# A change to a kernel

A Trainium2 kernel in raw Bass. Each change is traced through the code before it is run; then its result is given, and at the end why.

## The reference

~~~python
import numpy as np
import jax
import jax.numpy as jnp
def _softmax(x, axis=-1):
    return jax.nn.softmax(x, axis=axis)
def _gelu(x):
    return jax.nn.gelu(x, approximate=True)
def _silu(x):
    return jax.nn.silu(x)
def _sigmoid(x):
    return jax.nn.sigmoid(x)
def _layernorm(x, axis=-1, eps=1e-05):
    m = jnp.mean(x, axis=axis, keepdims=True)
    v = jnp.var(x, axis=axis, keepdims=True)
    return (x - m) / jnp.sqrt(v + eps)
def _scatter_add(tgt, idx, src, axis=0):
    return tgt.at[idx].add(src)
def _segment_sum(src, seg, n):
    return jax.ops.segment_sum(src, seg, n)
kernel_name = 'mk_prb_d1_jaxref_r8_953e90'
def setup_inputs(seed: int=0):
    np.random.seed(seed)
    _w = jnp.asarray
    def _L0_attn_setup():
        import math
        import jax, jax.numpy as jnp
        import numpy as np
        B, S, D, H = (4, 128, 128, 16)
        HD = D // H
        EPS = 1e-05
        def _sinusoidal_encodings(length, d):
            pos = jnp.arange(length, dtype=jnp.float32)
            inv_freq = 1.0 / 10000.0 ** (jnp.arange(0.0, d, 2.0) / d)
            angles = pos[:, None] * inv_freq[None, :]
            enc = jnp.zeros((length, d), dtype=jnp.float32)
            enc = enc.at[:, 0::2].set(jnp.sin(angles))
            enc = enc.at[:, 1::2].set(jnp.cos(angles))
            return enc
        def _relative_shift(emb):
            b, h, l1, l2 = emb.shape
            padded = jnp.concatenate([jnp.zeros((b, h, l1, 1), emb.dtype), emb], axis=-1)
            padded = padded.reshape(b, h, l2 + 1, l1)
            return padded[:, :, 1:, :].reshape(b, h, l1, l2)
        key = jax.random.key(seed)
        ks = jax.random.split(key, 12)
        s = 0.02
        inp = {'x': jax.random.normal(ks[0], (B, S, D), dtype=jnp.float32), 'Wq': jax.random.normal(ks[1], (D, D), dtype=jnp.float32) * s, 'bq': jnp.zeros((D,), jnp.float32), 'Wk': jax.random.normal(ks[2], (D, D), dtype=jnp.float32) * s, 'bk': jnp.zeros((D,), jnp.float32), 'Wv': jax.random.normal(ks[3], (D, D), dtype=jnp.float32) * s, 'bv': jnp.zeros((D,), jnp.float32), 'Wpos': jax.random.normal(ks[4], (D, D), dtype=jnp.float32) * s, 'Wf': jax.random.normal(ks[5], (D, D), dtype=jnp.float32) * s, 'bf': jnp.zeros((D,), jnp.float32), 'u': jax.random.normal(ks[6], (H, HD), dtype=jnp.float32) * s, 'v': jax.random.normal(ks[7], (H, HD), dtype=jnp.float32) * s, 'gamma': jnp.ones((D,), jnp.float32), 'beta': jnp.zeros((D,), jnp.float32)}
        return inp
    _L0_attn_in = _L0_attn_setup()
    def _L0_ffn_setup():
        import jax, jax.numpy as jnp
        import numpy as np
        B, T, D, F, E, TOPK = (4, 256, 128, 344, 8, 2)
        key = jax.random.key(seed)
        k1, k2, k3, k4 = jax.random.split(key, 4)
        x = jax.random.normal(k1, (B, T, D), dtype=jnp.float32)
        W13 = jax.random.normal(k2, (E, D, 2 * F), dtype=jnp.float32) * 0.02
        W2 = jax.random.normal(k3, (E, F, D), dtype=jnp.float32) * 0.02
        Wr = jax.random.normal(k4, (D, E), dtype=jnp.float32) * 0.02
        return {'x': x, 'W13': W13, 'W2': W2, 'Wr': Wr}
    _L0_ffn_in = _L0_ffn_setup()
    _d = {'L0_attn_x': _L0_attn_in['x'], 'L0_attn_Wq': _L0_attn_in['Wq'], 'L0_attn_bq': _L0_attn_in['bq'], 'L0_attn_Wk': _L0_attn_in['Wk'], 'L0_attn_bk': _L0_attn_in['bk'], 'L0_attn_Wv': _L0_attn_in['Wv'], 'L0_attn_bv': _L0_attn_in['bv'], 'L0_attn_Wpos': _L0_attn_in['Wpos'], 'L0_attn_Wf': _L0_attn_in['Wf'], 'L0_attn_bf': _L0_attn_in['bf'], 'L0_attn_u': _L0_attn_in['u'], 'L0_attn_v': _L0_attn_in['v'], 'L0_attn_gamma': _L0_attn_in['gamma'], 'L0_attn_beta': _L0_attn_in['beta'], 'L0_ffn_W13': _L0_ffn_in['W13'], 'L0_ffn_W2': _L0_ffn_in['W2'], 'L0_ffn_Wr': _L0_ffn_in['Wr']}
    _x0 = _d['L0_attn_x']
    _d['L0_attn_x'] = jax.random.normal(jax.random.fold_in(jax.random.key(seed), 1), (8, 512, 128), dtype=_x0.dtype)
    del _x0
    return _d
def reference(L0_attn_x, L0_attn_Wq, L0_attn_bq, L0_attn_Wk, L0_attn_bk, L0_attn_Wv, L0_attn_bv, L0_attn_Wpos, L0_attn_Wf, L0_attn_bf, L0_attn_u, L0_attn_v, L0_attn_gamma, L0_attn_beta, L0_ffn_W13, L0_ffn_W2, L0_ffn_Wr):
    def _L0_attn_ref(x, Wq, bq, Wk, bk, Wv, bv, Wpos, Wf, bf, u, v, gamma, beta):
        import math
        import jax, jax.numpy as jnp
        import numpy as np
        B, S, D, H = (4, 128, 128, 16)
        HD = D // H
        EPS = 1e-05
        def _sinusoidal_encodings(length, d):
            pos = jnp.arange(length, dtype=jnp.float32)
            inv_freq = 1.0 / 10000.0 ** (jnp.arange(0.0, d, 2.0) / d)
            angles = pos[:, None] * inv_freq[None, :]
            enc = jnp.zeros((length, d), dtype=jnp.float32)
            enc = enc.at[:, 0::2].set(jnp.sin(angles))
            enc = enc.at[:, 1::2].set(jnp.cos(angles))
            return enc
        def _relative_shift(emb):
            b, h, l1, l2 = emb.shape
            padded = jnp.concatenate([jnp.zeros((b, h, l1, 1), emb.dtype), emb], axis=-1)
            padded = padded.reshape(b, h, l2 + 1, l1)
            return padded[:, :, 1:, :].reshape(b, h, l1, l2)
        b, s, d = x.shape
        mu = jnp.mean(x, axis=-1, keepdims=True)
        var = jnp.mean((x - mu) ** 2, axis=-1, keepdims=True)
        xn = (x - mu) * jax.lax.rsqrt(var + EPS) * gamma + beta
        pe = _sinusoidal_encodings(s, d)
        q = (xn @ Wq + bq).reshape(b, s, H, HD)
        k = (xn @ Wk + bk).reshape(b, s, H, HD)
        val = (xn @ Wv + bv).reshape(b, s, H, HD)
        p = (pe @ Wpos).reshape(s, H, HD)
        AC = jnp.einsum('bihd,bjhd->bhij', q + u, k)
        BD = jnp.einsum('bihd,jhd->bhij', q + v, p)
        BD = _relative_shift(BD)
        attn = jax.nn.softmax((AC + BD) / math.sqrt(d), axis=-1)
        out = jnp.einsum('bhij,bjhd->bihd', attn, val).reshape(b, s, d)
        out = out @ Wf + bf
        return out
    def _L0_ffn_ref(x, W13, W2, Wr):
        import jax, jax.numpy as jnp
        import numpy as np
        B, T, D, F, E, TOPK = (4, 256, 128, 344, 8, 2)
        b, t, d = x.shape
        xf = x.reshape(-1, d)
        n = xf.shape[0]
        logits = xf @ Wr
        probs = jax.nn.softmax(logits, axis=-1)
        top_probs, top_idx = jax.lax.top_k(probs, TOPK)
        top_probs = top_probs / top_probs.sum(axis=-1, keepdims=True)
        cw = jnp.zeros((n, E), dtype=xf.dtype).at[jnp.arange(n)[:, None], top_idx].add(top_probs)
        out = jnp.zeros_like(xf)
        for e in range(E):
            x13 = xf @ W13[e]
            x1, x3 = jnp.split(x13, 2, axis=-1)
            h = jax.nn.silu(x1) * x3
            out = out + cw[:, e:e + 1] * (h @ W2[e])
        return out.reshape(b, t, d)
    x = L0_attn_x
    xn = _layernorm(x, axis=-1)
    x = x + _L0_attn_ref(xn, L0_attn_Wq, L0_attn_bq, L0_attn_Wk, L0_attn_bk, L0_attn_Wv, L0_attn_bv, L0_attn_Wpos, L0_attn_Wf, L0_attn_bf, L0_attn_u, L0_attn_v, L0_attn_gamma, L0_attn_beta) + _L0_ffn_ref(xn, L0_ffn_W13, L0_ffn_W2, L0_ffn_Wr)
    return x
_drawn_inputs = setup_inputs
def setup_inputs(seed=0):
    import zlib
    import numpy as np
    out = dict(_drawn_inputs(seed))
    spreads = {'L0_attn_bq': (0.0, 2.0),
     'L0_attn_bk': (0.0, 2.0),
     'L0_attn_bv': (0.0, 2.0),
     'L0_attn_bf': (0.0, 0.421),
     'L0_attn_gamma': (1.0, 0.6),
     'L0_attn_beta': (0.0, 0.8)}
    factors = {'L0_attn_Wq': 8.0,
     'L0_attn_Wk': 8.0,
     'L0_attn_Wv': 8.0,
     'L0_attn_Wpos': 24.894,
     'L0_attn_u': 64.0,
     'L0_attn_v': 64.0,
     'L0_ffn_W13': 8.0,
     'L0_ffn_W2': 8.0,
     'L0_ffn_Wr': 8.0}
    for name, (base, spread) in spreads.items():
        noise = np.random.default_rng([zlib.crc32(name.encode()), seed]).standard_normal(out[name].shape)
        drawn = base * np.exp(spread * noise) if base else spread * noise
        out[name] = jnp.asarray(drawn.astype(out[name].dtype))
    for name, factor in factors.items():
        out[name] = (out[name] * factor).astype(out[name].dtype)
    return out
~~~

## The kernel

This version passes the check below. Parts that the changes do not touch are left out, as marked.

~~~python
from contextlib import ExitStack
import concourse.bass as bass
from concourse import mybir
ALU = mybir.AluOpType
ACT = mybir.ActivationFunctionType
AX = mybir.AxisListType
F32 = mybir.dt.float32
F16 = mybir.dt.float16
ds = bass.ds
P = 128
EPS = 1e-5
TOPK = 2
def build(nc, x, Wq, bq, Wk, bk, Wv, bv, Wpos, Wf, bf, u, v, gamma, beta, W13, W2, Wr, peT, ident, sel, tri, out):
    B, S, D = x.shape
    H, HD = u.shape
    E, F, _ = W2.shape
    T = S // P
    GH = 4
    NG = H // GH
    N = B * NG
    U = GH * T
    FT = -(-F // P)
    FW = [min(P, F - P * f) for f in range(FT)]
    NU = B * E // N
    SCALE = 1.0 / float(D) ** 0.5
    SLOT = P // GH
    assert D == P and S == T * P and SLOT == 4 * HD and NU == 2 and E == 8 and NG == 4
    GATE_AT = {0: (0, 0), 2: (0, 1), 6: (0, 2), 8: (1, 0), 10: (1, 1), 14: (1, 2)}
    LINEAR_AT = {1: (0, 0), 5: (0, 1), 7: (0, 2), 9: (1, 0), 13: (1, 1), 15: (1, 2)}
    DOWN_AT = {3: (1, (0, 1)), 4: (1, (2, 3)), 11: (0, (0, 1)), 12: (0, (2, 3))}
    with ExitStack() as ctx:
        def sb(name, shape, dt=F32):
            return ctx.enter_context(nc.sbuf_tensor(name, shape, dt))
# ... lines 34 to 51 stand in the diff
        rs = sb("rs", [P, U])
        turned = sb("turned", [P, D])
# ... lines 54 to 83 stand in the diff
        cols = Pb_f[:, 3 * D:3 * D + 8]
# ... lines 85 to 91 left out
        rd2 = Pb_f[:, 3 * D + 120:3 * D + 120 + T]
# ... lines 93 to 106 stand in the diff
        def j_ring(su, f):
            return (FT * su + f) % 2
# ... lines 109 to 113 left out
        RA = 3
        LT, LL, LV = 2, 3, 4
        names = """pjT pjc pjm pja v_hi v_lo thi oc ou c_in w_in0 w_in1 x_in w13_hi w13_lo w2_hi w2_lo
# ... lines 117 to 120 left out
            ac bd bdev ttr ex_d t te pv rsd oev x1d x3d thd a_d h_d hhi hlo y accs
# ... lines 122 to 127 stand in the diff
        NCONST = 17
        block = ctx.enter_context(nc.Block())
        def ge(eng, name, value):
            if isinstance(value, int) and value < 1:
                return
            eng.wait_ge(s[name] if isinstance(name, str) else name, value)
        def met(eng):
            eng.sem_inc(s["met"], 1)
# ... lines 136 to 138 left out
        def _(sp):
# ... lines 140 to 143 left out
            for r, a in enumerate((bq, bk, u, v, gamma, beta)):
                a1 = a.rearrange("h d -> (h d)") if len(a.shape) == 2 else a
# ... lines 146 to 165 stand in the diff
                if not isinstance(n, int) or n > 0:
                    ge(sp, s_bdr[g], 16 * n)
                    met(sp)
                sp.dma_start(scratch[g].rearrange("(p w) -> p w", p=P),
                             bdw[:, g % 2, :, :].rearrange("p t s -> p (t s)")).then_inc(s_bdw[g % 2], 16)
            def read_scores(n, g):
                ge(sp, s_bdw[g % 2], 16 * (2 * n + g // 2 + 1))
                met(sp)
                ge(sp, "t", U * (n - 1) + T * (g + 1))
# ... lines 175 to 188 stand in the diff
                        read_scores(n, g + RA)
# ... lines 190 to 195 stand in the diff
                body(n, False)
            body(N - 1, True)
            for b in range(B):
                ge(sp, "accs", T * (NU * NG * (E - 1) + b + 1))
                ge(sp, "pja", NG * (b + 1)) if b < B - 1 else ge(sp, "fo", 1)
                sp.dma_start(out[b].rearrange("(p t) d -> p (t d)", t=T),
                             acc[:, b, :, :].rearrange("p t d -> p (t d)")).then_inc(s_out, 16)
# ... lines 203 to 208 stand in the diff
                pool.tensor_copy(w13[:, 0, e, :], wstage[:, r, :]).then_inc(s["w13_hi"], 1)
                pool.tensor_copy(w2[:, 0, e, 0:FT - 1, :], w2stage[:, r, 0:FT - 1, :]).then_inc(s["w2_hi"], 1)
                pool.tensor_copy(w2[0:FW[-1], 0, e, FT - 1, :], w2stage[0:FW[-1], r, FT - 1, :]).then_inc(s["w2_hi"], 1)
                pool.wait_ge(s["w13_hi"], e + 1)
                pool.tensor_tensor(w13[:, 1, e, :], wstage[:, r, :], w13[:, 0, e, :], ALU.subtract).then_inc(s["w13_lo"], 1)
# ... lines 214 to 217 left out
                pool.tensor_tensor(w2[0:FW[-1], 1, e, FT - 1, :], w2stage[0:FW[-1], r, FT - 1, :],
                                   w2[0:FW[-1], 0, e, FT - 1, :], ALU.subtract).then_inc(s["w2_lo"], 1)
            for b in range(B):
# ... lines 221 to 237 stand in the diff
                pool.tensor_tensor(tmp[:, :, :], o[:, :, 0, :], o[:, :, 1, :], ALU.add).then_inc(s["ou"], 1)
# ... lines 239 to 252 left out
            def body(n, first=False, project=False):
                for i in range(U):
                    if i in LINEAR_AT:
                        split_hidden(n, *LINEAR_AT[i])
                    if i == LV and not first:
                        norm_heads(n - 1)
                    if i == GATHER_AT and project:
                        gather_tile(n)
# ... lines 261 to 273 left out
        def _(act):
# ... lines 275 to 277 left out
            act.activation(pT_h, bank[2][:, :], ACT.Copy).then_inc(s["p_hi"], 1)
            for g in range(NG):
                act.wait_ge(s["p_rep"], g + 1)
                act.activation(pall[:, g, :], bank[3 + g % 2][:, :], ACT.Copy).then_inc(s["p_all"], 1)
# ... lines 282 to 294 stand in the diff
                    ins = act.activation(v_part(b, c, 0), v_rows(c), ACT.Copy)
                ins.then_inc(s["v_hi"], 1)
            def batch(b, r, first=False):
# ... lines 298 to 308 stand in the diff
                act.activation(x2T[:, r, :].rearrange("p (q t) -> p q t", t=T),
                               bank[1][:, :].rearrange("p (t q) -> p q t", t=T),
                               ACT.Identity, bias=cols[:, 5:6], scale=cols[:, 4:5]).then_inc(s["x2Tc"], 1)
# ... lines 312 to 314 left out
            batch(1, 1)
# ... lines 316 to 331 stand in the diff
                    ge(act, s_bdw[g % 2], 16 * (2 * n + g // 2))
                ge(act, "bd", U * n + i + 1)
                act.activation(bdw[:, g % 2, t, 1:S + 1], bd_ps[:, :], ACT.Copy).then_inc(s["bdev"], 1)
# ... lines 335 to 340 left out
            def evac_hi(n, i):
# ... lines 342 to 344 left out
                act.activation(PTh[:, i % 2, :], tp_ps[i % 2][:, :], ACT.Copy).then_inc(s["thi"], 1)
            def gate(n, su, f):
                j = NU * FT * n + FT * su + f
                w = FW[f]
# ... lines 349 to 365 stand in the diff
                    elif not first:
                        evac_hi(n - 1, U + i - LT)
                    if i == TURN_AT and project:
                        evac_turned(n)
            def evac_turned(n):
# ... lines 371 to 390 stand in the diff
            ge(act, "fT", 1)
            act.activation(lastT, bank[0][:, :], ACT.Copy).then_inc(s["fTc"], 1)
        @block.tensor
        def _(pe):
            pe.wait_ge(s["c_in"], 16 * 18)
            pe.transpose(misc[:, 0:7], rows, idf[0:7, 0:7]).then_inc(s["rowsT"], 1)
            pe.matmul(bank[2][:, :], wp_sb, pe_sb, start=True, stop=True).then_inc(s["p_mm"], 1)
            pe.wait_ge(s["p_hi"], 1)
            pe.wait_ge(s["p_lo"], 1)
# ... lines 400 to 406 stand in the diff
            def batch(b, r):
                pe.wait_ge(s["nrm1"], b + 1)
                ge(pe, "xlo", b)
                for t in range(T):
                    mm = pe.transpose(bank[0][:, t * P:(t + 1) * P], xn1[:, r, t, :],
# ... lines 412 to 415 left out
                for t in range(T):
                    mm = pe.transpose(bank[1][:, t * P:(t + 1) * P], xn2[:, r, t, :],
                                      idf[:, :])
                mm.then_inc(s["x2Tm"], 1)
# ... lines 420 to 426 stand in the diff
                for c in range(T):
                    mm = pe.matmul(bank[5][:, c * D:(c + 1) * D],
                                   x2T[:, r, c * P:(c + 1) * P], wv_sb, start=True, stop=True)
                mm.then_inc(s["qkv"], 1)
                pe.wait_ge(s["xlo"], b + 1)
                terms = hi_lo_terms(4)
                for t in range(T):
                    for m, (a, w) in enumerate(terms):
                        mm = pe.matmul(misc[:, ds((b * T + t) * E, E)],
                                       xnT[:, a, ds(b, 1), t * P:(t + 1) * P].rearrange("p a s -> p (a s)"),
                                       wr_l if w else wr_h, start=(m == 0), stop=(m == 3))
                mm.then_inc(s["lgm"], 1)
            batch(0, 0)
            batch(1, 1)
# ... lines 441 to 478 stand in the diff
            def transposes(n, i):
# ... lines 480 to 482 left out
                for c in range(T):
                    mm = pe.transpose(tp_ps[i % 2][:, c * P:(c + 1) * P], bdr[:, i // T, i % T, c * P:(c + 1) * P], idf[:, :])
                mm.then_inc(s["t"], 1)
            def weighted_v(n, i):
# ... lines 487 to 492 left out
                for m, (c, pt) in enumerate(steps):
                    mm = pe.matmul(misc[:, i * 2 * HD:(i + 1) * 2 * HD], pt[:, i % 2, c * P:(c + 1) * P],
                                   vv[:, ds(n, 1), c, g, :, :].rearrange("p a k d -> p (a k d)"),
                                   start=(m == 0), stop=(m == len(steps) - 1))
                mm.then_inc(s["pv"], 1)
            def hidden(n, su, f, linear):
                j = NU * FT * n + FT * su + f
# ... lines 500 to 507 stand in the diff
                                   w13[:, wp, ds(e, 1), o + P * f:o + P * f + w].rearrange("p a m -> p (a m)"),
                                   xnT[:, xp, ds(b, 1), :].rearrange("p a s -> p (a s)"),
                                   start=(m == 0), stop=(m == 2))
                mm.then_inc(s[done], 1)
            def down(n, su, t):
                y = T * (NU * n + su) + t
                e = n // NG
# ... lines 515 to 526 stand in the diff
            def turn_tile(n):
                ge(pe, "gath", n - NG + 1)
                ge(pe, "accs", T * NU * n)
                pe.transpose(y_ps[:, 0:P], turned[:, :], idf[:, :]).then_inc(s["pjT"], 1)
# ... lines 531 to 537 stand in the diff
                        position_scores(n + 1, i)
                    if i >= LV:
                        weighted_v(n, i - LV)
                    elif not first:
                        weighted_v(n - 1, U + i - LV)
                    if i >= LT:
                        transposes(n, i - LT)
                    elif not first:
                        transposes(n - 1, U + i - LT)
                    if project and i == TURN_AT:
                        turn_tile(n)
                    if project and i == PROJECT_AT:
# ... lines 550 to 561 stand in the diff
                        hidden(n, *LINEAR_AT[i], linear=True)
                    su, tiles = DOWN_AT.get(i, (0, ()))
# ... lines 564 to 585 stand in the diff
                if i - LT < U:
# ... lines 587 to 590 left out
            for t in range(T):
                mm = pe.transpose(bank[0][:, t * P:(t + 1) * P], last[:, t, :], idf[:, :])
# ... lines 593 to 599 left out
        def _(dve):
# ... lines 601 to 621 left out
            def normed(b, src, dst, mv, sd, rd, s_sd, s_rd, s_nrm):
                ge(dve, s_sd, b + 1)
                V.reciprocal(rd, sd).then_inc(s[s_rd], 1)
                ge(dve, s_rd, b + 1)
                for t in range(T):
                    ins = V.tensor_scalar(dst(t), src(t), mv[:, t, 0:1], rd[:, t:t + 1], ALU.subtract, ALU.mult)
# ... lines 628 to 646 stand in the diff
                                bank[5][:, :].rearrange("p (c d) -> p c d", c=T),
                                bv_bc.unsqueeze(1).broadcast_to([P, T, D]), ALU.add).then_inc(s["v_c"], 1)
# ... lines 649 to 653 left out
            def batch(b, r, first=False):
# ... lines 655 to 658 left out
                normed(b, x0, x1, mv1, sd1, rd1, "sd", "rd", "nrm1")
# ... lines 660 to 670 stand in the diff
            batch(1, 1)
# ... lines 672 to 686 stand in the diff
                chain[0] += 1
                dve.wait_ge(s["selq"], chain[0])
            dve.wait_ge(s["lgm"], B)
# ... lines 690 to 706 left out
            step(V.reciprocal(rden, den))
# ... lines 708 to 717 stand in the diff
                ge(dve, "ac", k + 1)
# ... lines 719 to 748 left out
                V.tensor_tensor(h, h, x3_ps[0:w, :], ALU.mult).then_inc(s["h_d"], 1)
# ... lines 750 to 758 left out
            def add_experts(n, i, first):
                su, tiles = DOWN_AT.get(i, (0, ()))
# ... lines 761 to 763 left out
            def add_tile(n):
                ge(dve, "pjm", n - NG + 1)
# ... lines 766 to 785 stand in the diff
                        times_linear(n, *LINEAR_AT[i - 1])
                    if i == 0 and not first:
                        times_linear(n - 1, *LINEAR_AT[U - 1])
# ... lines 789 to 802 stand in the diff
            times_linear(N - 1, *LINEAR_AT[U - 1])
# ... lines 804 to 813 left out
def shape_constants(S, D, H, HD, E):
# ... lines 815 to 817 left out
    angles = pos[:, None] * inv_freq[None, :].astype(np.float32)
# ... lines 819 to 834 stand in the diff
    import concourse.bacc as _bacc
# ... lines 836 to 840 left out
    B, S, D = given['L0_attn_x'].shape
    H, HD = given['L0_attn_u'].shape
    E = given['L0_ffn_Wr'].shape[1]
# ... lines 844 to 851 left out
~~~

## The check

Each version is built for the chip and then run in the instruction-level simulator with its race detector on. The run must end, and the outputs must be finite and agree with the reference within bounds. A version can fail by a data race, a semaphore race, a deadlock, NaN or inf, wrong values, a read of memory that it has not written, or a refusal by the build. The simulator fills memory that was never written with NaN and refuses most reads of bytes that still belong to an earlier tile. The race detector takes semaphore waits and drains, with what follows from them, as order. Queue order serves between TensorE's matmuls and transposes, except in the row-tile case below; on another engine it does not order a compute instruction's write after an earlier compute instruction's read, whatever the distance. It also counts as data races, when nothing orders them, two engines on one PSUM bank and 32-partition quadrant, reads included; two matmuls from different row tiles of one tiling mode into one bank and quadrant; and two Pool instructions in which different Q7 cores both read or both write the same 16 partitions, the cores being counted from each operand's start partition. A wait on an engine's compute instruction covers its earlier compute instructions. Most reads of SBUF or PSUM bytes last written under another tensor's name are refused, padding included.

## Change 1, to the kernel above

~~~diff
--- before.py
+++ after.py
@@ -34,18 +34,19 @@
         def sem(name):
             return ctx.enter_context(nc.semaphore(name))
         scratch = nc.dram_tensor("scratch", [GH, S * (S + 1)], F32).ap()
+        records = nc.dram_tensor("records", [GH + B * H, SLOT, 3, S], F16).ap()
         acc = sb("acc", [P, B, T, D])
         xnT = sb("xnT", [P, 2, B, S], F16)
-        quT = sb("quT", [P, 2, B, S], F16)
-        qvT = sb("qvT", [P, 2, B, S], F16)
-        kT = sb("kT", [P, 2, B, S], F16)
+        quT = sb("quT", [P, 2, 2, S], F16)
+        qvT = sb("qvT", [P, 2, 2, S], F16)
+        kT = sb("kT", [P, 2, 2, S], F16)
         heads = sb("heads", [P, N, U * HD])
         vv = heads[:, :, :].bitcast(F16).rearrange("p n (c g k d) -> p n c g k d", c=T, g=GH, k=2)
         w13 = sb("w13", [P, 2, E, 2 * F], F16)
         w2 = sb("w2", [P, 2, E, FT, D], F16)
         pall = sb("pall", [P, NG, S], F16)
         idf = sb("idf", [P, P])
-        selb = sb("selb", [P, 2, 2, NG, P], F16)
+        selb = sb("selb", [P, 2, NG, P], F16)
         cw = sb("cw", [P, B * T, E])
         wf_sb = sb("wf_sb", [P, D])
         sums = sb("sums", [P, 2, U])
@@ -54,30 +55,30 @@
         nmax = sb("nmax", [P, U])
         bdr = sb("bdr", [P, GH, T, S])
         bdw = sb("bdw", [P, 2, T, S + 1])
-        qus = sb("qus", [P, S], F16)
-        qvs = sb("qvs", [P, S], F16)
-        ks = sb("ks", [P, S], F16)
+        slots = sb("slots", [P, 3, S], F16)
+        qus, ks, qvs = (slots[:, j, :] for j in range(3))
         ps = sb("ps", [P, S], F16)
         PTh = sb("PTh", [P, 2, S], F16)
         PTl = sb("PTl", [P, 2, S], F16)
         tmp = sb("tmp", [P, U, HD])
         ob = sb("ob", [P, U * 2 * HD])
         hb = sb("hb", [P, 2, S])
-        hh = sb("hh", [P, FT, S], F16)
-        hl = sb("hl", [P, FT, S], F16)
+        hh = sb("hh", [P, 2, FT, S], F16)
+        hl = sb("hl", [P, 2, FT, S], F16)
+        stage = sb("stage", [P, 4 * F + 2 * FT * D])
+        small = sb("small", [P, 2 * S])
         bank = [ctx.enter_context(nc.psum_tensor(f"bank{i}", [P, 512], F32)) for i in range(8)]
         ac_ps, y_ps, bd_ps, tp_ps, x1_ps, x3_ps, misc = bank[0], bank[1], bank[2], bank[3:5], bank[5], bank[6], bank[7]
         bdr_f = bdr[:, :, :, :].rearrange("p a t s -> p (a t s)")
         xn1 = bdr_f[:, 0:2 * S].rearrange("p (r t d) -> p r t d", r=2, t=T)
         xn2 = bdr_f[:, 2 * S:4 * S].rearrange("p (r t d) -> p r t d", r=2, t=T)
         x2T = bdr_f[:, 4 * S:6 * S].rearrange("p (r s) -> p r s", r=2)
-        bdw_f = bdw[:, :, :, :].rearrange("p a t s -> p (a t s)")
-        wstage = bdw_f[:, 0:2 * 2 * F].rearrange("p (r f) -> p r f", r=2)
-        w2stage = bdw_f[:, 4 * F:4 * F + 2 * FT * D].rearrange("p (r f d) -> p r f d", r=2, f=FT)
+        wstage = stage[:, 0:2 * 2 * F].rearrange("p (r f) -> p r f", r=2)
+        w2stage = stage[:, 4 * F:4 * F + 2 * FT * D].rearrange("p (r f d) -> p r f d", r=2, f=FT)
         Sb_f = bdr_f[:, 6 * S:8 * S]
         wq_sb, wk_sb, wv_sb, wp_sb = (Sb_f[:, i * D:(i + 1) * D] for i in range(4))
         pe_sb = Sb_f[:, 4 * D:4 * D + S]
-        Pb_f = bdr_f[:, 8 * S:10 * S]
+        Pb_f = small[:, :]
         rows = Pb_f[0:7, 0:D]
         bv_bc = Pb_f[:, D:2 * D]
         bf_bc = Pb_f[:, 2 * D:3 * D]
@@ -93,14 +94,14 @@
         tri_sb = Pb_f[:, 4 * D:4 * D + E * E].rearrange("p (e j) -> p e j", j=E)
         BT = B * T
         lg = Pb_f[:, 5 * D:5 * D + BT * E].rearrange("p (i e) -> p i e", e=E)
-        wr_h = qus[:, 0:E]
-        wr_l = qus[:, E:2 * E]
-        pT_h, pT_l = qvs[:, :], ks[:, :]
+        wr_h = ps[:, 0:E]
+        wr_l = ps[:, E:2 * E]
+        pT_h, pT_l = PTh[:, 0, :], PTl[:, 0, :]
         mx = hb[:, 0, 0:BT]
         den = hb[:, 0, 64:64 + BT]
         rden = hb[:, 0, 128:128 + BT]
         rank = hb[:, 1, 0:BT * E].rearrange("p (i e) -> p i e", e=E)
-        cmp1 = bdr_f[:, 4 * S:4 * S + BT * E * E].rearrange("p (i e j) -> p i e j", e=E, j=E)
+        cmp1 = bdr_f[:, 8 * S:8 * S + BT * E * E].rearrange("p (i e j) -> p i e j", e=E, j=E)
         cmp2 = bdr_f[:, 12 * S:12 * S + BT * E * E].rearrange("p (i e j) -> p i e j", e=E, j=E)
         last = bdr[:, 0, 0, :].rearrange("p (t d) -> p t d", t=T)
         lastT = bdr[:, 0, 1, :]
@@ -122,6 +123,8 @@
             met gath fT fTc fy fo""".split()
         s = {n: sem(n) for n in names}
         s_bdw = [sem("bd_written0"), sem("bd_written1")]
+        s_rec = [sem("records_written0"), sem("records_written1")]
+        s_slot = [sem(f"slot{g}_loaded") for g in range(GH)]
         s_bdr = [sem(f"bd_read{g}") for g in range(GH)]
         s_out = sem("out_written")
         s_w = [s["w_in0"], s["w_in1"]]
@@ -146,20 +149,57 @@
                 sp.dma_start(rows[r:r + 1, :], a1.rearrange("(a d) -> a d", a=1)).then_inc(s["c_in"], 16)
             sp.dma_start(rows[6:7, :], bq.rearrange("(a d) -> a d", a=1)).then_inc(s["c_in"], 16)
             for dst, a in ((wq_sb, Wq), (wk_sb, Wk), (wv_sb, Wv), (wp_sb, Wpos), (wf_sb[:, :], Wf), (wr_f, Wr),
-                           (pe_sb, peT), (idf[:, :], ident), (selb[:, :, :, :, :], sel)):
+                           (pe_sb, peT), (idf[:, :], ident), (selb[:, :, :, :], sel)):
                 sp.dma_start(dst, a).then_inc(s["c_in"], 16)
             sp.dma_start(bv_bc, bv.partition_broadcast(P)).then_inc(s["c_in"], 16)
             sp.dma_start(bf_bc, bf.partition_broadcast(P)).then_inc(s["c_in"], 16)
             sp.dma_start(tri_sb.rearrange("p e j -> p (e j)"), tri.partition_broadcast(P)).then_inc(s["mask"], 16)
             sp.wait_ge(s["x_in"], 16)
             load_x(1, B)
-            for e in range(E):
-                r = e % 2
+            def load_expert(e, r):
                 ge(sp, "w2_lo", e - 1)
-                sp.dma_start(wstage[:, r, :], W13[e]).then_inc(s_w[r], 16)
+                if not isinstance(e, int):
+                    met(sp)
+                sp.dma_start(wstage[:, r, :], W13[e] if isinstance(e, int) else
+                             W13[ds(e, 1)].rearrange("a p f -> p (a f)")).then_inc(s_w[r], 16)
+                w2_e = W2[ds(e, 1)].rearrange("a f d -> (a f) d")
                 sp.dma_start(w2stage[:, r, 0:FT - 1, :],
-                             W2[e, 0:(FT - 1) * P, :].rearrange("(f p) d -> p f d", p=P)).then_inc(s_w[r], 16)
-                sp.dma_start(w2stage[0:FW[-1], r, FT - 1, :], W2[e, (FT - 1) * P:F, :]).then_inc(s_w[r], 16)
+                             w2_e[0:(FT - 1) * P, :].rearrange("(f p) d -> p f d", p=P)).then_inc(s_w[r], 16)
+                sp.dma_start(w2stage[0:FW[-1], r, FT - 1, :], w2_e[(FT - 1) * P:F, :]).then_inc(s_w[r], 16)
+            def write_records(b, r):
+                for name, j, src, ahead, parts in (("qv_lo", 0, quT, GH, (0, 0, 1, 1)), ("qv_lo", 2, qvT, 0, (0, 0, 1, 1)),
+                                                   ("k_lo", 1, kT, GH, (0, 1, 0, 1))):
+                    ge(sp, name, b + 1)
+                    if not isinstance(b, int):
+                        met(sp)
+                    for c, part in enumerate(parts):
+                        sp.dma_start(records[ds(b * H + ahead, H), HD * c:HD * (c + 1), j, :],
+                                     src[:, part, r, :]).then_inc(s_rec[r], 16)
+            for r in range(2):
+                load_expert(r, r)
+            for r in range(2):
+                write_records(r, r)
+                load_expert(2 + r, r)
+            with sp.Fori(1, B // 2 - 1) as i:
+                for r in range(2):
+                    write_records(2 * i + r, r)
+                    load_expert(2 * i + 2 + r, r)
+            for r in range(2):
+                write_records(B - 2 + r, r)
+            def load_slot(n, g):
+                if not isinstance(n, int) or n >= 0:
+                    ge(sp, "bd", U * n + T * (g + 1))
+                    met(sp)
+                rows_g = slice(SLOT * g, SLOT * (g + 1))
+                known = isinstance(n, int)
+                j0, j1 = 2 if known and n < 0 else 0, 2 if known and n == N - 1 else 3
+                sp.dma_start(slots[rows_g, j0:j1, :],
+                             records[ds((n + 1) * GH + g, 1), :, j0:j1, :].rearrange("a r j s -> (a r) j s")
+                             ).then_inc(s_slot[g], 16)
+                if j1 == 3:
+                    m = (n + 1) % NG
+                    sp.dma_start(ps[rows_g, :], pall[rows_g, ds(m, 1), :].rearrange("p a s -> p (a s)")
+                                 ).then_inc(s_slot[g], 16)
             def write_scores(n, g):
                 ge(sp, "bdev", U * n + T * (g + 1))
                 met(sp)
@@ -175,14 +215,21 @@
                 met(sp)
                 sp.dma_start(bdr[:, g, :, :].rearrange("p t s -> p (t s)"),
                              scratch[g, S:S * (S + 1)].rearrange("(p w) -> p w", p=P)).then_inc(s_bdr[g], 16)
-            ge(sp, "w2_lo", E)
+            sp.wait_ge(s["p_all"], NG)
+            sp.wait_ge(s["lgm"], B)
+            for r in range(2):
+                ge(sp, s_rec[r], 16 * 12 * B // 2)
             for g in range(GH):
+                load_slot(-1, g)
+            for g in range(GH):
+                load_slot(0, g)
                 write_scores(0, g)
             ge(sp, "x2Tm", B)
             read_scores(0, 0)
+            ge(sp, "qkv", 3 * B)
+            read_scores(0, 1)
             ge(sp, "cwd", 1)
-            for g in range(1, RA):
-                read_scores(0, g)
+            read_scores(0, 2)
             def body(n, last):
                 for g in range(GH):
                     if g + RA < GH:
@@ -190,6 +237,7 @@
                     elif not last:
                         read_scores(n + 1, g + RA - GH)
                     if not last:
+                        load_slot(n + 1, g)
                         write_scores(n + 1, g)
             body(0, False)
             with sp.Fori(1, N - 1) as n:
@@ -203,6 +251,7 @@
             sp.wait_ge(s_out, 16 * B)
         @block.gpsimd
         def _(pool):
+            pool.memset(bdw[:, :, :, 0:1], 0.0).then_inc(s["zc"], 1)
             for e in range(E):
                 r = e % 2
                 pool.wait_ge(s_w[r], 48 * (e // 2 + 1))
@@ -221,17 +270,15 @@
                 pool.wait_ge(s["nrm1"], b + 1)
                 pool.tensor_tensor(acc[:, b, :, :], acc[:, b, :, :],
                                    bf_bc.unsqueeze(1).broadcast_to([P, T, D]), ALU.add).then_inc(s["accd"], 1)
-            pool.wait_ge(s["w2_lo"], E)
-            pool.memset(bdw[:, :, :, 0:1], 0.0).then_inc(s["zc"], 1)
             def split_hidden(n, su, f):
                 j = NU * FT * n + FT * su + f
                 w = FW[f]
                 ge(pool, "h_d", j + 1)
-                ge(pool, "y", T * (NU * n + su))
+                ge(pool, "y", T * (NU * (n - 1) + su + 1))
                 met(pool)
-                pool.tensor_copy(hh[0:w, f, :], hb[0:w, j_ring(su, f), :]).then_inc(s["hhi"], 1)
+                pool.tensor_copy(hh[0:w, su, f, :], hb[0:w, j_ring(su, f), :]).then_inc(s["hhi"], 1)
                 ge(pool, "hhi", j + 1)
-                pool.tensor_tensor(hl[0:w, f, :], hb[0:w, j_ring(su, f), :], hh[0:w, f, :], ALU.subtract).then_inc(s["hlo"], 1)
+                pool.tensor_tensor(hl[0:w, su, f, :], hb[0:w, j_ring(su, f), :], hh[0:w, su, f, :], ALU.subtract).then_inc(s["hlo"], 1)
             def norm_heads(n):
                 ge(pool, "oc", n + 1)
                 o = ob[:, :].rearrange("p (i k d) -> p i k d", k=2, d=HD)
@@ -282,13 +329,17 @@
             act.wait_ge(s["cols_s"], 2)
             def of_batch(a, b):
                 return a[:, 0, ds(b, 1), :].rearrange("p a s -> p (a s)")
-            def high_q(b):
+            def high_q(b, r):
+                if isinstance(b, int):
+                    ge(act, s_rec[r], 16 * 12 * (b // 2))
+                else:
+                    ge(act, s_rec[r], 8 * 12 * (b - r))
                 ge(act, "qkv", 3 * b + 1)
-                act.activation(of_batch(quT, b), bank[3][:, :], ACT.Identity, bias=cols[:, 6:7]).then_inc(s["qu_hi"], 1)
-                act.activation(of_batch(qvT, b), bank[3][:, :], ACT.Identity, bias=cols[:, 7:8]).then_inc(s["qv_hi"], 1)
-            def high_k(b):
+                act.activation(quT[:, 0, r, :], bank[3][:, :], ACT.Identity, bias=cols[:, 6:7]).then_inc(s["qu_hi"], 1)
+                act.activation(qvT[:, 0, r, :], bank[3][:, :], ACT.Identity, bias=cols[:, 7:8]).then_inc(s["qv_hi"], 1)
+            def high_k(b, r):
                 ge(act, "qkv", 3 * b + 2)
-                act.activation(of_batch(kT, b), bank[4][:, :], ACT.Identity, bias=cols[:, 1:2]).then_inc(s["k_hi"], 1)
+                act.activation(kT[:, 0, r, :], bank[4][:, :], ACT.Identity, bias=cols[:, 1:2]).then_inc(s["k_hi"], 1)
             def high_v(b):
                 ge(act, "v_c", b + 1)
                 for c in range(T):
@@ -298,11 +349,11 @@
                 ge(act, "ve", b + 1)
                 act.activation(sd1, sd1, ACT.Sqrt).then_inc(s["sd"], 1)
                 if not first:
-                    high_q(b - 1)
+                    high_q(b - 1, 1 - r)
                 ge(act, "ve2", b + 1)
                 act.activation(sd2, sd2, ACT.Sqrt).then_inc(s["sd2"], 1)
                 if not first:
-                    high_k(b - 1)
+                    high_k(b - 1, 1 - r)
                 ge(act, "x1T", b + 1)
                 act.activation(of_batch(xnT, b), bank[0][:, :], ACT.Copy).then_inc(s["xhi"], 1)
                 ge(act, "x2Tm", b + 1)
@@ -316,16 +367,9 @@
             with act.Fori(1, B // 2) as i:
                 for r in range(2):
                     batch(2 * i + r, r)
-            high_q(B - 1)
-            high_k(B - 1)
+            high_q(B - 1, 1)
+            high_k(B - 1, 1)
             high_v(B - 1)
-            def evac_qv(n):
-                ge(act, "qrep", n + 1)
-                act.activation(qvs[:, :].rearrange("p (t q) -> p t q", t=T),
-                               bd_ps[:, :].rearrange("p (q t) -> p t q", t=T), ACT.Copy).then_inc(s["qvs_r"], 1)
-            def evac_k(n):
-                ge(act, "krep", n + 1)
-                act.activation(ks[:, :], x3_ps[:, :], ACT.Copy).then_inc(s["ks_r"], 1)
             def evac_scores(n, i):
                 g, t = divmod(i, T)
                 if t == 0:
@@ -349,17 +393,12 @@
                 ge(act, "x1d", j + 1)
                 ge(act, "hlo", j - 1)
                 act.activation(hb[0:w, j_ring(su, f), :], x1_ps[0:w, :], ACT.Tanh, scale=0.5).then_inc(s["thd"], 1)
-            def body(n, first, last, ahead=True, project=False):
+            def body(n, first, last, project=False):
                 for i in range(U):
                     if not last:
                         evac_scores(n + 1, i)
                     if i - 1 in GATE_AT:
                         gate(n, *GATE_AT[i - 1])
-                    if i == U - 1 and not last:
-                        ge(act, "ac", U * (n + 1))
-                        evac_k(n + 1)
-                        if ahead:
-                            evac_qv(n + 2)
                     softmax_exp(n, i)
                     if i >= LT:
                         evac_hi(n, i - LT)
@@ -371,20 +410,17 @@
                 ge(act, "pjT", n - NG + 1)
                 act.activation(turned[:, :], y_ps[:, 0:P], ACT.Copy).then_inc(s["pjc"], 1)
             act.wait_ge(s["zc"], 1)
-            evac_qv(0)
             for i in range(U):
                 if i == T:
                     act.wait_ge(s["route"], 1)
                     act.activation(lg, lg, ACT.Exp).then_inc(s["ex"], 1)
                 evac_scores(0, i)
-            evac_k(0)
-            evac_qv(1)
             body(0, True, False)
             with act.Fori(1, NG) as n:
                 body(n, False, False)
             with act.Fori(NG, N - 2) as n:
                 body(n, False, False, project=True)
-            body(N - 2, False, False, ahead=False, project=True)
+            body(N - 2, False, False, project=True)
             body(N - 1, False, True, project=True)
             for i in range(U - LT, U):
                 evac_hi(N - 1, i)
@@ -400,7 +436,7 @@
             for g in range(NG):
                 ge(pe, "p_all", g - 1)
                 for part, src in enumerate((pT_h, pT_l)):
-                    mm = pe.matmul(bank[3 + g % 2][:, :], selb[:, 1, part, g, :], src, start=(part == 0), stop=(part == 1))
+                    mm = pe.matmul(bank[3 + g % 2][:, :], selb[:, part, g, :], src, start=(part == 0), stop=(part == 1))
                 mm.then_inc(s["p_rep"], 1)
             pe.wait_ge(s["p_all"], NG)
             pe.wait_ge(s["wr_lo"], 1)
@@ -420,7 +456,8 @@
                 pe.wait_ge(s["x2Tc"], b + 1)
                 xt = x2T[:, r, :]
                 ge(pe, "qv_lo", b)
-                pe.matmul(bank[3][:, :], wq_sb, xt, start=True, stop=True).then_inc(s["qkv"], 1)
+                pe.matmul(bank[3][:, :].rearrange("p (t q) -> p t q", t=T), wq_sb,
+                          xt.rearrange("p (q t) -> p t q", t=T), start=True, stop=True).then_inc(s["qkv"], 1)
                 ge(pe, "k_lo", b)
                 pe.matmul(bank[4][:, :], wk_sb, xt, start=True, stop=True).then_inc(s["qkv"], 1)
                 ge(pe, "v_c", b)
@@ -441,38 +478,17 @@
             with pe.Fori(1, B // 2) as i:
                 for r in range(2):
                     batch(2 * i + r, r)
-            pe.wait_ge(s["qv_lo"], B)
-            def replicate(dst, src, pattern, n):
-                for part in range(2):
-                    mm = pe.matmul(dst[:, :], selb[:, pattern, part, ds(n % NG, 1), :].rearrange("p a m -> p (a m)"),
-                                   src[:, part, ds(n // NG, 1), :].rearrange("p a s -> p (a s)"),
-                                   start=(part == 0), stop=(part == 1))
-                return mm
-            def rep_qv(n):
-                if not isinstance(n, int) or n > 0:
-                    ge(pe, "bdev", U * n)
-                replicate(bd_ps, qvT, 0, n).then_inc(s["qrep"], 1)
-            def rep_qu(n):
-                if not isinstance(n, int) or n > 0:
-                    ge(pe, "accs", T * (NU * n - 1))
-                replicate(y_ps, quT, 0, n).then_inc(s["vrep"], 1)
-            def rep_k(n):
-                if not isinstance(n, int) or n > 0:
-                    ge(pe, "h_d", NU * FT * n - 1)
-                replicate(x3_ps, kT, 1, n).then_inc(s["krep"], 1)
             def position_scores(n, i):
                 g, t = divmod(i, T)
-                if i == 0:
-                    ge(pe, "qvs_r", n + 1)
-                    ge(pe, "ps_r", n + 1)
+                if t == 0:
+                    ge(pe, s_slot[g], 32 * (n + 1))
                 ge(pe, "bdev", U * n + i)
                 r = slice(SLOT * g, SLOT * (g + 1))
                 pe.matmul(bd_ps[:, :], qvs[r, t * P:(t + 1) * P], ps[r, :], start=True, stop=True).then_inc(s["bd"], 1)
             def content_scores(n, i):
                 g, t = divmod(i, T)
-                if i == 0:
-                    ge(pe, "qus_r", n + 1)
-                    ge(pe, "ks_r", n + 1)
+                if t == 0:
+                    ge(pe, s_slot[g], 32 * N + 16 if isinstance(n, int) and n == N - 1 else 32 * (n + 2))
                 ge(pe, "ttr", U * n + i)
                 r = slice(SLOT * g, SLOT * (g + 1))
                 pe.matmul(ac_ps[:, :], qus[r, t * P:(t + 1) * P], ks[r, :], start=True, stop=True).then_inc(s["ac"], 1)
@@ -500,8 +516,6 @@
                 w = FW[f]
                 dst, o, free, done = (x3_ps, F, "h_d", "x3d") if linear else (x1_ps, 0, "a_d", "x1d")
                 ge(pe, free, j)
-                if linear and (su, f) == LINEAR_AT[U - 1] and not (isinstance(n, int) and n == N - 1):
-                    ge(pe, "ks_r", n + 2)
                 e, b = n // NG, NU * (n % NG) + su
                 for m, (wp, xp) in enumerate(hi_lo_terms(3)):
                     mm = pe.matmul(dst[0:w, :],
@@ -515,12 +529,11 @@
                 if t == 0:
                     ge(pe, "hlo", FT * (NU * n + su) + FT)
                     ge(pe, "accs", T * (NU * n + su))
-                    ge(pe, "qus_r", N if isinstance(n, int) and n + su >= N else n + su + 1)
                 o = t * D
                 steps = [(f, hp, wp) for f in range(FT) for hp, wp in hi_lo_terms(3)]
                 for m, (f, hp, wp) in enumerate(steps):
                     w = FW[f]
-                    h = (hl if hp else hh)[0:w, f, t * P:(t + 1) * P]
+                    h = (hl if hp else hh)[0:w, su, f, t * P:(t + 1) * P]
                     mm = pe.matmul(y_ps[:, o:o + D], h, w2[0:w, wp, ds(e, 1), f, :].rearrange("p a d -> p (a d)"),
                                    start=(m == 0), stop=(m == len(steps) - 1))
                 mm.then_inc(s["y"], 1)
@@ -531,7 +544,7 @@
             def project_tile(n):
                 ge(pe, "pjc", n - NG + 1)
                 pe.matmul(y_ps[:, 0:D], turned[:, :], wf_sb[:, :], start=True, stop=True).then_inc(s["pjm"], 1)
-            def body(n, first, last, ahead=True, project=False):
+            def body(n, first, last, project=False):
                 for i in range(U):
                     content_scores(n, i)
                     if not last:
@@ -550,12 +563,6 @@
                         project_tile(n)
                     if project and i == min(k for k in DOWN_AT if k > PROJECT_AT):
                         ge(pe, "pja", n - NG + 1)
-                    if i == U - 2 and not last:
-                        rep_qu(n + 1)
-                    if i == U - 1 and not last:
-                        rep_k(n + 1)
-                        if ahead:
-                            rep_qv(n + 2)
                     if i in GATE_AT:
                         hidden(n, *GATE_AT[i], linear=False)
                     if i in LINEAR_AT:
@@ -564,22 +571,18 @@
                     for t in tiles:
                         if not (su and first):
                             down(n - su, su, t)
-            rep_qv(0)
             for i in range(U):
                 position_scores(0, i)
             pe.wait_ge(s["lgc"], 1)
             pe.wait_ge(s["v_lo"], B)
             pe.wait_ge(s["k_lo"], B)
             pe.wait_ge(s["w2_lo"], E)
-            rep_qu(0)
-            rep_k(0)
-            rep_qv(1)
             body(0, True, False)
             with pe.Fori(1, NG) as n:
                 body(n, False, False)
             with pe.Fori(NG, N - 2) as n:
                 body(n, False, False, project=True)
-            body(N - 2, False, False, ahead=False, project=True)
+            body(N - 2, False, False, project=True)
             body(N - 1, False, True, project=True)
             for i in range(U, U + LV):
                 weighted_v(N - 1, i - LV)
@@ -628,19 +631,19 @@
                 ins.then_inc(s[s_nrm], 1)
             def low(b, name, dst, src, hi, bias, after):
                 ge(dve, after, b + 1)
-                one = lambda a: a[:, ds(b, 1), :].rearrange("p a s -> p (a s)")
                 if bias is None:
-                    V.tensor_tensor(one(dst), src, one(hi), ALU.subtract).then_inc(s[name], 1)
+                    V.tensor_tensor(dst, src, hi, ALU.subtract).then_inc(s[name], 1)
                 else:
-                    V.scalar_tensor_tensor(out=one(dst), in0=src, scalar=bias, in1=one(hi), op0=ALU.add,
+                    V.scalar_tensor_tensor(out=dst, in0=src, scalar=bias, in1=hi, op0=ALU.add,
                                            op1=ALU.subtract).then_inc(s[name], 1)
             def low_x(b):
-                low(b, "xlo", xnT[:, 1], bank[0][:, :], xnT[:, 0], None, "xhi")
-            def low_q(b):
-                low(b, "qu_lo", quT[:, 1], bank[3][:, :], quT[:, 0], cols[:, 6:7], "qv_hi")
-                low(b, "qv_lo", qvT[:, 1], bank[3][:, :], qvT[:, 0], cols[:, 7:8], "qv_hi")
-            def low_k_v(b):
-                low(b, "k_lo", kT[:, 1], bank[4][:, :], kT[:, 0], cols[:, 1:2], "k_hi")
+                x_lo, x_hi = (xnT[:, k, ds(b, 1), :].rearrange("p a s -> p (a s)") for k in (1, 0))
+                low(b, "xlo", x_lo, bank[0][:, :], x_hi, None, "xhi")
+            def low_q(b, r):
+                low(b, "qu_lo", quT[:, 1, r, :], bank[3][:, :], quT[:, 0, r, :], cols[:, 6:7], "qv_hi")
+                low(b, "qv_lo", qvT[:, 1, r, :], bank[3][:, :], qvT[:, 0, r, :], cols[:, 7:8], "qv_hi")
+            def low_k_v(b, r):
+                low(b, "k_lo", kT[:, 1, r, :], bank[4][:, :], kT[:, 0, r, :], cols[:, 1:2], "k_hi")
                 ge(dve, "qkv", 3 * b + 3)
                 ge(dve, "v_lo", b)
                 V.tensor_tensor(hb[:, 0, :].rearrange("p (c d) -> p c d", c=T),
@@ -660,11 +663,11 @@
                 ge(dve, "nrm1", b + 1)
                 row_stats(b, x1, mv2, sd2, "st2", "ag2", "ve2", "nrm2")
                 if not first:
-                    low_q(b - 1)
+                    low_q(b - 1, 1 - r)
                 normed(b, x1, x2, mv2, sd2, rd2, "sd2", "rd2", "nrm2")
                 low_x(b)
                 if not first:
-                    low_k_v(b - 1)
+                    low_k_v(b - 1, 1 - r)
                     low_v(b - 1)
             batch(0, 0, first=True)
             dve.wait_ge(s["x_in"], 32)
@@ -672,15 +675,9 @@
             with dve.Fori(1, B // 2) as i:
                 for r in range(2):
                     batch(2 * i + r, r)
-            low_q(B - 1)
-            low_k_v(B - 1)
+            low_q(B - 1, 1)
+            low_k_v(B - 1, 1)
             low_v(B - 1)
-            def copy_p(n):
-                ge(dve, "p_all", NG)
-                if not isinstance(n, int) or n > 0:
-                    ge(dve, "bd", U * n)
-                V.tensor_copy(ps[:, :], pall[:, ds(n % NG, 1), :].rearrange("p a s -> p (a s)")).then_inc(s["ps_r"], 1)
-            copy_p(0)
             chain = [0]
             def step(ins):
                 ins.then_inc(s["selq"], 1)
@@ -708,10 +705,6 @@
             V.tensor_tensor(cw[:, :, :], rank, rden.unsqueeze(2).broadcast_to([P, BT, E]), ALU.mult).then_inc(s["cwd"], 1)
             dve.wait_ge(s["accd"], B)
             dve.wait_ge(s["cwd"], 1)
-            def evac_qu(n):
-                ge(dve, "vrep", n + 1)
-                V.tensor_copy(qus[:, :].rearrange("p (t q) -> p t q", t=T),
-                              y_ps[:, :].rearrange("p (q t) -> p t q", t=T)).then_inc(s["qus_r"], 1)
             def add_scores(n, i):
                 g, t = divmod(i, T)
                 k = U * n + i
@@ -766,20 +759,16 @@
                 ge(dve, "accs", T * NU * n)
                 a = acc[:, ds(n // NG - 1, 1), ds(n % NG, 1), :].rearrange("p a t d -> p (a t d)")
                 V.tensor_tensor(a, a, y_ps[:, 0:D], ALU.add).then_inc(s["pja"], 1)
-            def body(n, first, last, ahead=True, project=False):
+            def body(n, first, last, project=False):
                 for i in range(U):
                     if i < U:
                         add_scores(n, i)
-                        if i == U - 1 and not last:
-                            evac_qu(n + 1)
                         if i >= LL:
                             evac_T(n, i - LL)
                         elif not first:
                             evac_T(n - 1, U + i - LL)
                         if i == LV - 1 and not first:
                             evac_out(n - 1)
-                        if i == U - 1 and ahead and not last:
-                            copy_p(n + 2)
                     if i - 1 in GATE_AT:
                         silu2(n, *GATE_AT[i - 1])
                     if i - 1 in LINEAR_AT:
@@ -789,14 +778,12 @@
                     if i - 1 == PROJECT_AT and project:
                         add_tile(n)
                     add_experts(n, i - 1, first)
-            evac_qu(0)
-            copy_p(1)
             body(0, True, False)
             with dve.Fori(1, NG) as n:
                 body(n, False, False)
             with dve.Fori(NG, N - 2) as n:
                 body(n, False, False, project=True)
-            body(N - 2, False, False, ahead=False, project=True)
+            body(N - 2, False, False, project=True)
             body(N - 1, False, True, project=True)
             for i in range(U - LL, U):
                 evac_T(N - 1, i)
@@ -819,16 +806,15 @@
     pe = np.zeros((S, D), np.float32)
     pe[:, 0::2] = np.sin(angles)
     pe[:, 1::2] = np.cos(angles)
-    sel = np.zeros((H, HD, 2, 2, H // 4, 4, 4, HD), np.float16)
+    sel = np.zeros((H, HD, 2, H // 4, 4, 4, HD), np.float16)
     for h in range(H):
         for d in range(HD):
-            for pattern, parts in enumerate(((0, 0, 1, 1), (0, 1, 0, 1))):
-                for copy, part in enumerate(parts):
-                    sel[h, d, pattern, part, h // 4, h % 4, copy, d] = 1.0
+            for copy, part in enumerate((0, 1, 0, 1)):
+                sel[h, d, part, h // 4, h % 4, copy, d] = 1.0
     tri = np.tril(np.ones((E, E), np.float32), -1)
     return {
         "peT": np.ascontiguousarray(pe.T), "ident": np.eye(128, dtype=np.float32),
-        "sel": sel.reshape(H * HD, 2, 2, H // 4, 128), "tri": tri.reshape(-1),
+        "sel": sel.reshape(H * HD, 2, H // 4, 128), "tri": tri.reshape(-1),
     }
 def kernel(**inputs):
     import numpy as _np
~~~

### Trace

1. Hunks in order, with B=8, S=512, N=32, NG=GH=T=4, U=16, E=8, FT=3, HD=8, SLOT=32.
 - Allocation: DRAM `records` [132,32,3,512] is new. `quT/qvT/kT` become two-batch rings. `selb` loses its pattern axis. `slots` [P,3,S] holds qus, ks, qvs. `hh/hl` gain a `su` axis. `stage` and `small` leave bdw and bdr. `wr_h/wr_l`, `pT_h/pT_l` and `cmp1` move.
 - Semaphores `s_rec[2]` and `s_slot[4]` are added.
 - SP: `load_expert`, `write_records` and `load_slot` are added, the waits ahead of the first `read_scores` change, and `load_slot(n + 1, g)` goes into `body`.
 - Pool: the `zc` memset moves to the front, and `split_hidden` waits on `y` differently.
 - ACT: `high_q/high_k` use the ring; `evac_qv` and `evac_k` go.
 - PE: the q matmul is permuted, replication goes, and the score matmuls wait on `s_slot`.
 - DVE: low parts use the ring; `copy_p` and `evac_qu` go.
 - Host: `sel` is smaller.

2. Space: three tensors fall from 16384 to 4096 bytes per partition (-36864). `stage` adds 8576, `small` 4096, and `hh/hl` 6144 together. The total shrinks.

3. Do record rows match heads? Head h=4m+g of batch b is 16b+4m+g = 4n+g. qu and k are stored at 4n+g+4, qv at 4n+g. `load_slot(n,g)` reads row 4(n+1)+g, which gives qu and k of n and qv of n+1. `m = (n + 1) % NG` gives ps for n+1. Parts (0,0,1,1) against (0,1,0,1) give all four hi/lo products. The layout is right.

4. Ring reuse. `write_records(b, r)` issues 12 DMAs, so 192 on `s_rec[r]`. `high_q` waits 192*(b//2), or `8 * 12 * (b - r)` at run time: b=2 gives 192, b=3 gives 192, b=7 gives 576. The next same-parity batch is written out only after its `qv_lo`, so no later increments can fill the count. `kT` is covered because ACT's `high_q(b)` precedes `high_k(b)`, and DVE's low writes wait on `qv_hi` and `k_hi`. These writes are ordered.

5. Does the SP prologue stall? Experts 0,1 load, then records 0,1 interleave with experts 2,3; i=1,2 load 4 to 7; records 6,7 end it. Pool's expert loop depends only on loads, and `qv_lo` 1 and `k_lo` 1 come in DVE's batch 1. `high_q(2)` needs records 0, available by then. No cycle appears.
 The record DMAs pair a [16,8,512] DRAM view with a [128,512] SBUF source: 65536 elements each. The SBUF partition stays in dim 0. Whether the builder demands equal shapes is not settled by the printed lines; the Trainium skill does not say.

6. Moved scratch. `read_scores(0,1)` overwrites 4S..8S, holding x2T and the q/k/v weights; `ge(sp, "qkv", 3 * B)` covers those PE reads. `cmp1` now covers 8S..12S and `cmp2` 12S..16S, both released by `cwd` before g=2 and g=3. `wr_h/wr_l` inside `ps` are freed by `lgm` B before `load_slot(-1,g)`. `lg` ends at 5*128+256=896 within `small`'s 1024 columns.

7. `hh/hl`: the wait `T * (NU * (n - 1) + su + 1)` is the end of `down(n-1,su)`, the last reader of that `su` half. For n=1, su=0 it is 4. It holds.
 The q matmul's output column t*128+q takes x2T column 4q+t, the permutation formerly done by `evac_qv`. `qv_lo` B and replication waits go, but PE still waits `v_lo`, `k_lo` and `lgc` before `body(0)`, and bank 2 was drained by `p_hi` and `p_lo`.

8. Slot overwrite. `load_slot(n+1,g)` waits `bd` >= 16(n+1)+4(g+1). PE issues `content_scores(n,i)` before `position_scores(n+1,i)`, and PSUM writes land in program order, so the old qus, ks, qvs and ps of the group have been read. That is ordered.

9. Slot counts, first trips: `load_slot(-1)` gives 32, which `position_scores(0)` awaits; `load_slot(0)` gives 64, which `content_scores(0)` awaits. Middle, n=10: loads -1..10 total 384 = 32*12. Agreement.

10. Last trip: is `load_slot(31)` ever called with a Python integer? SP runs `body(0, False)`, then `with sp.Fori(1, N - 1) as n:` with `body(n, False)`, then `body(N - 1, True)`. The end is exclusive: PE's `Fori(NG, N - 2)` is followed by `body(N - 2, ...)`. So n=30 is inside the loop, and `load_slot(n + 1, g)` there means 31 with a run-time value. The static `body(31, True)` skips it through `if not last`.

11. Consequence: `known` is False, so `j0, j1` = 0, 3 on every trip. The special case `known and n == N - 1` is never reached. At n=30 the DMA reads `records[128+g, :, 0:3, :]`. Rows 128..131 receive j=0 and j=1 through `ahead`=4 (last batch: rows 116..131). For j=2, `ahead` is 0, so the last batch fills rows 112..127. Rows 128..131 at j=2 are written by nobody: 4*32*512 float16 values. The row index itself is within 132, so this is unwritten data, not an overrun.

12. Second consequence: the `j1 == 3` branch also issues the ps DMA, so load 31 adds 32 rather than 16. PE's `content_scores(31)` waits `32 * N + 16` = 1040 from 1024. Two DMAs in flight can fill those 16. The Trainium skill's DMA page warns that two DMAs sharing one semaphore let partial completions fill a count, so qus/ks might not have landed. This is a semaphore race, but PE meets that wait after the DMA is issued.

13. Could the unwritten bytes go unnoticed? They land in `qvs`, and no `position_scores(32)` uses them, so the outputs need not show them. The DMA's source read itself is of never-written memory, on every schedule, beginning with g=0 of trip n=30.

14. Weighing: the ring, scratch and slot hand-offs hold. The unwritten read of `records` is certain and met first; the 1040 wait is a second fault behind it. If the simulator passes a DMA copy of NaN silently, the semaphore race would be the failure instead. The forecast is a refused read of unwritten memory.

Verdict before the run: it reads memory that it has not written, or goes out of bounds (chance of passing: 5 in 100).

### Result

The version produced NaN or inf.

~~~text
NonfiniteError: records has 16384 nan elements, 33.33333333333333%
~~~

## Trying a fix

Steps 10 and 11 found this. The 49152 elements of one `records` row (32*3*512) include 16384 at j=2, the message's third; rows 128 to 131 lack them. Making trip N - 2 static reaches `known and n == N - 1`, also curing step 12's count.

~~~diff
--- before.py
+++ after.py
@@ -241,6 +241,7 @@
                         write_scores(n + 1, g)
             body(0, False)
-            with sp.Fori(1, N - 1) as n:
+            with sp.Fori(1, N - 2) as n:
                 body(n, False)
+            body(N - 2, False)
             body(N - 1, True)
             for b in range(B):
~~~

With n=31 a Python integer, `load_slot` copies only j=0 and j=1 and skips `ps`. The 32 loads from -1 to 30 give 1024 on each `s_slot[g]`, and the last adds 16, meeting PE's 1040 exactly. Every slot load follows a `bd` count behind PE's earlier waits. No space is added. The remaining risk is a race elsewhere in the change that the NaN stop hid, or wrong values. Chance of passing: 85 in 100.

The patched version passed the check.

The pass confirms that a static trip N - 2 removes the unwritten read; it was not run on a chip. The patch cures the fault for the check and gives up no part of the change: one trip leaves the run-time loop. The forecast's "Every slot load follows a `bd` count" is false: `load_slot(-1, g)` skips that wait and follows `lgm` and `s_rec`. No run tested the count of step 12 alone.

## Why change 1 failed

The rule comes from the check and the code: a DMA must not copy bytes that nothing wrote, and a case that tests for a Python integer is not taken for a value made from the index of a run-time loop. Before the change, SP's loop could include trip 30, because `body` had no such case; PE and ACT left the loop at `N - 2` and passed `ahead=False`. The NaN is the simulator's fill of memory that was never written, and by the code no `position_scores(32)` reads those `qvs` bytes.

On a chip. Only the checker objects to the copy of the unwritten bytes; by the code and the pages no harm to the result on a chip follows from that copy (not run).

The trace in hindsight. Steps 10 and 11 decided it, and both hold. The result settles step 13: the unwritten read did not go unnoticed, although nothing uses the bytes. Step 14's forecast and the verdict had the right read but the wrong class: the check reported NaN or inf, not a refused read of unwritten memory. Step 5's doubt about the builder's view of the record DMAs closes, because the version built and ran. Step 12's second fault was never reported by a run. By the code, the two DMAs of load 31 are not ordered against each other, so a count meant for one could be filled by both; the patched version lacks that, since its load 31 issues one DMA on each `s_slot[g]`.

To carry over. When a helper picks its last-trip case with `isinstance(n, int)`, check that the call which yields that last index passes a Python integer and not a value made from the index of a run-time loop, above all when it is called with `n + 1`.
